# A change to a kernel

A Trainium2 kernel in raw Bass. Each change is traced through the code before it is run; then its result is given, and at the end why.

## The inputs

From the reference program:

~~~python
kernel_name = 'mk_lm_tower_d1_tok_ids768_r4_e337ef'
~~~

The reference program's inputs, by name, type and shape:

~~~text
x: int32 [2, 2048]
L0_tok_tok_table: float32 [50257, 192]
L0_tok_pos_table: float32 [16, 192]
L0_tok_carry_W: float32 [192, 192]
L0_attn_w_qkv: float32 [192, 576]
L0_attn_w_out: float32 [192, 192]
L0_ffn_v_w: float32 [192]
L0_ffn_v_b: float32 []
L0_ffn_gate_w: float32 [192, 8]
L0_ffn_gate_b: float32 [8]
L0_ffn_w1: float32 [8, 192, 768]
L0_ffn_b1: float32 [8, 768]
L0_ffn_w2: float32 [8, 768, 192]
L0_ffn_b2: float32 [8, 192]
L0_ffn_out_w: float32 [2, 192]
L0_ffn_out_b: float32 [192]
L0_ffn_bk_scale: float32 [192]
~~~

## The kernel

This version passes the check below. Parts that the changes do not touch are left out, as marked.

~~~python
import numpy as np
import concourse.bass as bass
from concourse import mybir
from contextlib import ExitStack
F32 = mybir.dt.float32
BF16 = mybir.dt.bfloat16
I32 = mybir.dt.int32
U32 = mybir.dt.uint32
ALU = mybir.AluOpType
ACT = mybir.ActivationFunctionType
AX = mybir.AxisListType
P = 128
B, S, C = 2, 2048, 192
H, D = 12, 16
E, F = 8, 768
N = B * S
CB = C - P
TB = S // P
NT = B * TB
CT = 4
CW = CT * P
NCH = N // CW
QC = S // CW
# ... lines 24 to 27 left out
ET = (2 * N + E * (P - 1)) // P
# ... lines 29 to 31 left out
FEAT_CLAMP = 10.0
# ... lines 33 to 36 left out
class Tally:
    def __init__(self, sem, base=0):
        self.sem, self.base, self.n = sem, base, 0
    def add(self, ins, k=1):
        ins.then_inc(self.sem, k)
        self.n += k
        return self.base + self.n
def ds(start, n):
    return bass.ds(start, n)
def hold(eng, sem, value):
    eng.wait_ge(sem, value)
    eng.nop(nofuse=True)
# ... lines 49 to 52 left out
        sb = lambda name, shape, dt=F32: ctx.enter_context(nc.sbuf_tensor(name, shape, dt))
        ps = lambda name, shape, dt=F32: ctx.enter_context(nc.psum_tensor(name, shape, dt))
        sem = lambda name: ctx.enter_context(nc.semaphore(name))
# ... lines 56 to 69 left out
        xa, xb = sb("x1_t_a", [P, CW]), sb("x1_t_b", [CB, CW])
# ... lines 71 to 75 left out
        loaded = sem("a_loaded")
        ids_in = sem("a_ids_in")
        gathered = [sem("a_gathered0"), sem("a_gathered1")]
# ... lines 79 to 88 left out
        xt_ready = sem("a_xt_ready")
# ... lines 90 to 99 left out
            def _(sp):
                sp.dma_start(idx[:], x.rearrange("b (p c) -> p b c", c=TB)).then_inc(ids_in, 16)
                for dst, src in ((ct_a[:], carry_t[0:P]), (ct_b[:], carry_t[P:C]), (prt_a[:], pos_rev_t[0:P]),
                                 (prt_b[:], pos_rev_t[P:C]), (wqk_a[:], w_qkv[0:P, 0:2 * C]),
                                 (wqk_b[:], w_qkv[P:C, 0:2 * C])):
                    sp.dma_start(dst, src).then_inc(loaded, 16)
                sp.dma_start(prow[:].rearrange("p c n -> p (c n)"),
                             pos_rev.rearrange("(a c) n -> a (c n)", a=1).to_broadcast([P, TB * C])).then_inc(loaded, 16)
                with sp.Fori(0, NCH) as i:
                    for m in range(3):
                        sp.wait_ge(piece1, 3 * i + m + 1)
                        sp.wait_ge(piece2, 3 * i + m + 1)
                        sp.wait_ge(piece3, 3 * i + m + 1)
                        sp.dma_start(g.qk_parts[:, P * m:P * (m + 1), ds(i * CW, CW)].rearrange("t p n -> p t n"),
                                     parts[:, m]).then_inc(stored, 16)
                    hold(sp, stored, 48 * i + 48)
# ... lines 116 to 237 left out
def attention(nc, g):
# ... lines 239 to 241 left out
    with ExitStack() as ctx:
        sb = lambda name, shape, dt=F32: ctx.enter_context(nc.sbuf_tensor(name, shape, dt))
        ps = lambda name, shape, dt=F32: ctx.enter_context(nc.psum_tensor(name, shape, dt))
        sem = lambda name: ctx.enter_context(nc.semaphore(name))
# ... lines 246 to 260 left out
        ones_made = sem("b_ones_made")
# ... lines 262 to 293 left out
        with nc.Block() as block:
            @block.sync
            def _(sp):
                load_k(sp, 0)
                load_q(sp, 0)
                load_q(sp, 1)
                load_k(sp, 1)
                load_q(sp, 2)
                load_q(sp, 3)
                with sp.Fori(1, NG - 1) as gg:
                    for r in range(QC):
                        sp.wait_ge(turn_done, gg * QC + r - 3)
                        load_q(sp, gg * QC + r)
                    load_k(sp, gg + 1)
                for r in range(QC):
                    sp.wait_ge(turn_done, (NG - 1) * QC + r - 3)
                    load_q(sp, (NG - 1) * QC + r)
# ... lines 311 to 334 left out
            def _(pe):
# ... lines 336 to 343 left out
                def sweep(i, kt, half):
                    h, t = kt // CT, kt % CT
                    pe.wait_ge(sweep_slots, i * SWEEP + 2 * kt + half + 1)
                    for c in range(2):
                        k0 = half * HALF + c * CW
                        ins = nc.tensor.matmul(ps_sweep[half][:, c * CW:(c + 1) * CW],
# ... lines 350 to 353 left out
                def mix(i, kt):
# ... lines 355 to 358 left out
                    for h in range(HG):
                        ins = nc.tensor.matmul(ps_out[32 * h:32 * (h + 1), :], vcur[:, kt, h, :], probs[:, kt % 2, h, :],
# ... lines 361 to 411 left out
            def _(act):
# ... lines 413 to 431 left out
            def _(dve):
# ... lines 433 to 445 left out
                def cut_max(i):
                    chain = Tally(neg_chain, i * 3)
# ... lines 448 to 488 left out
def mix_heads_and_gate(nc, g, w_out, gate_rows, gate_bias, w1, b1, w2, b2_rows):
    with ExitStack() as ctx:
        sb = lambda name, shape, dt=F32: ctx.enter_context(nc.sbuf_tensor(name, shape, dt))
        ps = lambda name, shape, dt=F32: ctx.enter_context(nc.psum_tensor(name, shape, dt))
        sem = lambda name: ctx.enter_context(nc.semaphore(name))
# ... lines 494 to 501 left out
        xa, xb = sb("x2_t_a", [P, CW]), sb("x2_t_b", [CB, CW])
# ... lines 503 to 506 left out
        loaded, weights_in = sem("c_loaded"), sem("c_weights_in")
        zeroed, zeros_made, sums_zeroed = sem("c_zeroed"), sem("c_zeros_made"), sem("c_sums_zeroed")
        heads_ready, mixed_out = sem("c_heads_ready"), sem("c_mixed_out")
        chained, var_ready, sd_ready = sem("c_chain"), sem("c_var_ready"), sem("c_sd_ready")
        x2_ready, turned, xt_ready = sem("c_x2_ready"), sem("c_turned"), sem("c_xt_ready")
        gated, gate_read, x2_stored = sem("c_gated"), sem("c_gate_read"), sem("c_x2_stored")
        with nc.Block() as block:
            @block.sync
            def _(sp):
# ... lines 516 to 523 left out
                sp.dma_start(g.w1_a[:], w1[:, 0:P, :].rearrange("e k f -> k e f")).then_inc(weights_in, 16)
                sp.dma_start(g.w1_b[0:CB], w1[:, P:C, :].rearrange("e k f -> k e f")).then_inc(weights_in, 16)
                sp.dma_start(g.w1_b[CB:CB + 1], b1.rearrange("(a e) f -> a e f", a=1)).then_inc(weights_in, 16)
                for e in range(E):
                    sp.dma_start(g.w2[:, e], w2[e].rearrange("(j k) n -> k j n", k=P)).then_inc(weights_in, 16)
                sp.wait_ge(zeros_made, 1)
                sp.dma_start(g.sums[0:N].rearrange("(t p) n -> p t n", p=P),
                             zeros[:].unsqueeze(1).to_broadcast([P, NT, C])).then_inc(sums_zeroed, 16)
                sp.dma_start(g.sums[N:N + P], zeros[:]).then_inc(sums_zeroed, 16)
                sp.dma_start(g.x2_rows[N:N + P], zeros[:]).then_inc(sums_zeroed, 16)
                with sp.Fori(0, NCH) as i:
                    sp.wait_ge(x2_ready, i + 1)
                    sp.dma_start(g.x2_rows[ds(i * CW, CW)].rearrange("(t p) n -> p t n", p=P), x2[:]).then_inc(x2_stored, 16)
                    hold(sp, x2_stored, 16 * i + 16)
                sp.wait_ge(sums_zeroed, 48)
                sp.wait_ge(weights_in, 16 * (4 + E))
            @block.gpsimd
            def _(pool):
                pool.memset(wo[:], 0.0).then_inc(zeroed, 1)
                pool.memset(zeros[:], 0.0).then_inc(zeros_made, 1)
            @block.scalar
            def _(act):
                with act.Fori(0, NCH) as i:
                    act.wait_ge(mixed_out, i)
                    nc.scalar.activation(heads[:], g.mixed[:, ds((i // QC) * HGS, HGS), ds((i % QC) * CW, CW)],
                                         ACT.Copy).then_inc(heads_ready, 1)
                    act.wait_ge(var_ready, i + 1)
                    nc.scalar.activation(sd[:], ve[:], ACT.Sqrt).then_inc(sd_ready, 1)
                    act.wait_ge(turned, i + 1)
                    act.wait_ge(gated, i)
                    nc.scalar.activation(xa[:], ps_ta[:], ACT.Copy).then_inc(xt_ready, 1)
                    nc.scalar.activation(xb[:], ps_tb[:], ACT.Copy).then_inc(xt_ready, 1)
            @block.tensor
            def _(pe):
                pe.wait_ge(loaded, 16 * 7)
                with pe.Fori(0, NCH) as i:
                    pe.wait_ge(heads_ready, i + 1)
                    pe.wait_ge(x2_ready, i)
                    for j in range(CT):
                        for a in range(HGS):
                            last = nc.tensor.matmul(ps_o[j // 2][:, (j % 2) * C:(j % 2 + 1) * C],
                                                    heads[:, a, j * P:(j + 1) * P], wo[:, a, :],
                                                    start=(a == 0), stop=(a == HGS - 1))
                    last.then_inc(mixed_out, 1)
                    pe.wait_ge(x2_ready, i + 1)
                    for j in range(CT):
                        nc.tensor.transpose(ps_ta[:, j * P:(j + 1) * P], x2[:, j, 0:P], g.ident[:])
                        last = nc.tensor.transpose(ps_tb[:, j * P:(j + 1) * P], x2[:, j, P:C], g.ident[:])
                    last.then_inc(turned, 1)
                    pe.wait_ge(xt_ready, 2 * i + 2)
                    pe.wait_ge(gate_read, i)
                    for j in range(CT):
                        dst = ps_l[:, j * (E + 1):(j + 1) * (E + 1)]
                        nc.tensor.matmul(dst, xa[:, j * P:(j + 1) * P], gw_a[:], start=True, stop=False)
                        last = nc.tensor.matmul(dst, xb[:, j * P:(j + 1) * P], gw_b[:], start=False, stop=True)
                    last.then_inc(gated, 1)
            @block.vector
            def _(dve):
                per_turn = 2 + 2 * CT + 1 + CT - 1
                with dve.Fori(0, NCH) as i:
                    chain = Tally(chained, i * per_turn)
# ... lines 585 to 588 left out
                    hold(dve, chain.sem, n)
# ... lines 590 to 592 left out
                    hold(dve, chain.sem, n)
                    for j in range(CT):
                        n = chain.add(nc.vector.bn_aggr(mv[:, j, :], stats[:, j, :]))
                    dve.wait_ge(chain.sem, n)
# ... lines 597 to 599 left out
                    dve.wait_ge(chain.sem, n)
                    dve.wait_ge(turned, i)
                    dve.wait_ge(x2_stored, 16 * i)
                    for j in range(CT):
                        ins = nc.vector.tensor_scalar(x2[:, j, :], g.h[:, ds(CT * i + j, 1), :]
# ... lines 605 to 608 left out
                        else:
                            ins.then_inc(x2_ready, 1)
                    assert chain.n == per_turn
                    dve.wait_ge(gated, i + 1)
                    dve.wait_ge(loaded, 16 * 7)
                    nc.vector.tensor_tensor(g.logits[:, ds(CT * i, CT), :],
                                            ps_l[:].rearrange("p (j n) -> p j n", j=CT),
                                            gb[:].unsqueeze(1).to_broadcast([P, CT, E + 1]), ALU.add).then_inc(gate_read, 1)
class Chain:
    def __init__(self, eng, sem):
        self.eng, self.sem, self.n = eng, sem, 0
    def step(self, ins):
        ins.then_inc(self.sem, 1)
        self.n += 1
        self.eng.wait_ge(self.sem, self.n)
def route(nc, g):
    with ExitStack() as ctx:
        sb = lambda name, shape, dt=F32: ctx.enter_context(nc.sbuf_tensor(name, shape, dt))
        ps = lambda name, shape, dt=F32: ctx.enter_context(nc.psum_tensor(name, shape, dt))
        sem = lambda name: ctx.enter_context(nc.semaphore(name))
# ... lines 629 to 636 left out
        before = sb("r_before", [P, P])
# ... lines 638 to 663 left out
        with nc.Block() as block:
            @block.gpsimd
            def _(pool):
                pool.iota(iota[:], [[1, P]], base=0, channel_multiplier=0,
                          allow_small_or_imprecise_dtypes=True).then_inc(const, 1)
                pool.iota(prefer[:], [[-1, E]], base=E, channel_multiplier=0,
                          allow_small_or_imprecise_dtypes=True).then_inc(const, 1)
                pool.iota(ids1[:], [[P, NT]], base=1, channel_multiplier=1,
                          allow_small_or_imprecise_dtypes=True).then_inc(const, 1)
                pool.iota(dummy[:], [[1, 1]], base=N + 1, channel_multiplier=1,
                          allow_small_or_imprecise_dtypes=True).then_inc(const, 1)
                pool.memset(before[:], 1.0).then_inc(const, 1)
                pool.memset(ones[:], 1.0).then_inc(const, 1)
                pool.memset(go_on[:], 1.0).then_inc(const, 1)
                pool.wait_ge(const, 7)
                pool.affine_select(out=before[:], in_=before[:], compare_op=ALU.is_gt, fill=0.0, base=0,
                                   pattern=[[1, P]], channel_multiplier=-1).then_inc(const, 1)
                pool.memset(go_on[:, :, 0:1], 0.0).then_inc(const, 1)
            @block.scalar
            def _(act):
                act.wait_ge(shifted, 1)
                nc.scalar.activation(ex[:], pr[:], ACT.Exp).then_inc(exped, 1)
            @block.tensor
            def _(pe):
                pe.wait_ge(const, 9)
                pe.wait_ge(picked, 1)
                mask = by_expert[:].rearrange("p e t -> p (e t)")
                nc.tensor.matmul(ps_rank[:], before[:], mask, start=True, stop=True)
                nc.tensor.matmul(ps_total[:], ones[:], mask, start=True, stop=True).then_inc(ranked, 1)
                def place(t, first=False, last=False):
                    for k in range(2):
                        pe.wait_ge(hot_ready, 2 * t + k + 1)
                        nc.tensor.matmul(ps_slots[:], hot[k][:], what[k][:].rearrange("p a j -> p (a j)"),
                                         start=(first and k == 0), stop=(last and k == 1)).then_inc(hot_slots, 1)
                place(0, first=True)
                with pe.Fori(1, NT - 1) as t:
                    place(t)
                place(NT - 1, last=True)
            @block.vector
            def _(dve):
# ... lines 704 to 708 left out
                v.tensor_tensor(pr[:], lg, wide(m[:]), ALU.subtract).then_inc(shifted, 1)
# ... lines 710 to 755 left out
                with dve.Fori(0, NT) as t:
                    for k in range(2):
# ... lines 758 to 761 left out
                        v.tensor_scalar(what[k][:, 1, :], iota[:, 0:ET], at, top[k][:, ds(t, 1)],
                                        ALU.is_equal, ALU.mult).then_inc(hot_ready, 1)
                dve.wait_ge(hot_slots, 2 + 2 * NT)
                c.step(v.tensor_copy(idf[:], ps_slots[:, 0:ET]))
                c.step(v.tensor_copy(g.slot_weight[:], ps_slots[:, ET:2 * ET]))
# ... lines 767 to 904 stand in the diff
        flip = sb("s_flip", [P, P])
        mats = sb("s_mats", [HI, P, 3, 5])
        w = sb("s_w", [HI, 2])
        num, nd = sb("s_num", [HI, 5]), sb("s_nd", [HI, 5])
        sq, norm, rnorm = sb("s_sq", [HI, 2]), sb("s_norm", [HI, 1]), sb("s_rnorm", [HI, 1])
        carry = sb("s_carry", [HI, 2, P])
        back = sb("s_back", [P, 2, B])
        win = sb("s_w_in", [P, 2, L])
        d = sb("s_d", [P, 2, TB, L])
        sqw, qw = sb("s_sq_wide", [P, 2, L]), sb("s_q_wide", [P, L])
        z = sb("s_z", [P, 2, B, TB])
# ... lines 916 to 931 stand in the diff
            @block.gpsimd
            def _(pool):
                pool.memset(flip[:], 0.0).then_inc(const, 1)
                pool.wait_ge(const, 1)
                pool.affine_select(out=flip[:], in_=flip[:], compare_op=ALU.not_equal, fill=1.0, base=-(P - 1),
                                   pattern=[[1, P]], channel_multiplier=1).then_inc(const, 1)
            @block.tensor
            def _(pe):
                pe.wait_ge(const, 2)
                pe.wait_ge(maps_made, 1)
                for s in range(2):
                    for col in range(2):
                        for ri in range(2):
                            q = (s * 2 + col) * 2 + ri
                            src = y[:, TB + s, ri, col, :]
# ... lines 947 to 959 stand in the diff
                c = Chain(dve, chained)
                logit = g.logits[:, :, E].rearrange("p (b c) -> p b c", b=B)
                for lanes, src in ((a[:, 0:B, :], logit), (a[:, B:L, :], logit[:, :, ::-1])):
                    c.step(v.tensor_scalar(lanes, src, V_MAX, -V_MAX, ALU.min, ALU.max))
# ... lines 964 to 967 left out
                for s in range(TB):
# ... lines 969 to 971 left out
                    c.step(v.tensor_tensor(t[:], t[:], y[:, s], ALU.subtract))
                    c.step(v.tensor_tensor(y[:, s + 2, 0], t[:, 0], y[:, s + 1, 1], ALU.add))
                    ins = v.tensor_tensor(y[:, s + 2, 1], t[:, 1], y[:, s + 1, 0], ALU.subtract)
                    if s < TB - 1:
# ... lines 976 to 986 stand in the diff
                    at = lambda s, col, ri: ps_m[lane, ((s * 2 + col) * 2 + ri) * P:((s * 2 + col) * 2 + ri + 1) * P]
                    for s, e0 in ((0, 0), (1, 3)):
                        for ri in range(2):
                            c.step(v.tensor_copy(mats[lane, :, 0, e0 + ri], at(s, 0, ri)))
                            c.step(v.tensor_copy(mats[lane, :, 1, e0 + ri], at(s, 1, ri)))
                        c.step(v.tensor_scalar(mats[lane, :, 2, e0], at(s, 1, 1), -1.0, None, ALU.mult))
# ... lines 993 to 1002 stand in the diff
                    m = chain.add(v.scalar_tensor_tensor(out=nd[:], in0=of(2), scalar=w[:, 1:2], in1=num[:], op0=ALU.mult, op1=ALU.add))
                    dve.wait_ge(chained, m)
                    m = chain.add(v.tensor_tensor_reduce(sq[:], nd[:, 3:5], nd[:, 3:5], 1.0, 0.0, ALU.mult, ALU.add, norm[:]))
                    dve.wait_ge(chained, m)
                    m = chain.add(v.reciprocal(rnorm[:], norm[:]))
                    dve.wait_ge(chained, m)
                    m = chain.add(v.tensor_tensor_reduce(sq[:], nd[:, 0:2], nd[:, 3:5], rnorm[:, 0:1], 0.0, ALU.mult, ALU.add, w[:, 0:1]))
                    dve.wait_ge(chained, m)
                    m = chain.add(v.tensor_tensor_reduce(sq[:], nd[:, 1:3], nd[:, 3:5], rnorm[:, 0:1], 0.0, ALU.mult, ALU.add, w[:, 1:2]))
# ... lines 1012 to 1058 stand in the diff
        part = ctx.enter_context(nc.sbuf_tensor("f_sums", [P, NCH, CT, C], F32))
        sums_in = [sem(f"f_sums_in{i}") for i in range(NCH)]
        done, stored = sem("f_done"), sem("f_stored")
        with nc.Block() as block:
            @block.sync
            def _(sp):
                for i in range(NCH):
                    sp.dma_start(part[:, i], g.sums[i * CW:(i + 1) * CW].rearrange("(t p) n -> p t n", p=P)).then_inc(sums_in[i], 16)
                for i in range(NCH):
                    b, c0 = i // QC, (i % QC) * CT
                    sp.wait_ge(done, i + 1)
                    sp.dma_start(out[b].rearrange("(p c) n -> p c n", c=TB)[:, c0:c0 + CT, :],
                                 g.h[:, i * CT:(i + 1) * CT, :]).then_inc(stored, 16)
                sp.wait_ge(stored, 16 * NCH)
            @block.vector
            def _(dve):
                for i in range(NCH):
                    dve.wait_ge(sums_in[i], 16)
                    hc = g.h[:, i * CT:(i + 1) * CT, :]
                    nc.vector.tensor_tensor(hc, hc, part[:, i], ALU.add).then_inc(done, 1)
def build(nc, x, tok_table, pos_rev, pos_rev_t, carry_t, w_qkv, w_out, gate_rows, gate_bias, w1, b1, w2, b2_rows,
# ... lines 1080 to 1082 left out
    g.x2_rows = nc.dram_tensor("x2_rows", [N + P, C], F32)
    g.sums = nc.dram_tensor("expert_sums", [N + P, C], F32)
    with ExitStack() as keep:
        sb = lambda ctx, name, shape, dt=F32: ctx.enter_context(nc.sbuf_tensor(name, shape, dt))
        g.ident = sb(keep, "ident", [P, P])
        g.h = sb(keep, "h", [P, NT, C])
        g.logits = sb(keep, "logits", [P, NT, E + 1])
        g.expert_of = sb(keep, "expert_of", [P, ET], I32)
        g.slot_token = sb(keep, "slot_token", [P, ET], I32)
        g.slot_weight = sb(keep, "slot_weight", [P, ET])
# ... lines 1093 to 1095 left out
            g.v = sb(attn, "v_all", [P, NT, C])
            embed_and_project(nc, g, x, tok_table, pos_rev, pos_rev_t, carry_t, w_qkv)
            attention(nc, g)
        g.b2 = sb(keep, "b2_all", [P, E, C])
        g.w1_a, g.w1_b = sb(keep, "w1_a", [P, E, F]), sb(keep, "w1_b", [CB + 1, E, F])
# ... lines 1101 to 1108 stand in the diff
    import concourse.bacc as _bacc
    from concourse import mybir as _mybir
    from concourse.bass_utils import run_bass_kernel_spmd as _run
    I = {k: _np.asarray(v) for k, v in inputs.items()}
    pos = I["L0_tok_pos_table"][::-1]
# ... lines 1114 to 1139 left out
~~~

## The check

Each version is built for the chip and then run in the instruction-level simulator with its race detector on. The run must end, and the outputs must be finite and agree with the reference within bounds. A version can fail by a data race, a semaphore race, a deadlock, NaN or inf, wrong values, a read of memory that it has not written, or a refusal by the build. The simulator fills memory that was never written with NaN and refuses most reads of bytes that still belong to an earlier tile.

## Change 1, to the kernel above

~~~diff
--- before.py
+++ after.py
@@ -767,138 +767,20 @@
                 c.step(v.tensor_scalar(unused[:], idf[:], 0.0, dummy[:, 0:1], ALU.is_equal, ALU.mult))
                 c.step(v.tensor_tensor(idf[:], idf[:], unused[:], ALU.add))
                 c.step(v.tensor_scalar(g.slot_token[:], idf[:], -1.0, None, ALU.add))
-def experts(nc, g):
+def experts_and_spectrum(nc, g, out_rows):
+    FT = F // P
+    L = 2 * B
+    HI = 32 + B
+    CARRY_STEPS = 3
+    CARRY_END = (P - 1) // CARRY_STEPS + 1
+    CARRY_END -= (CARRY_END + 1) % 2
+    RUN = CARRY_END + 3
+    RUN_STEPS = 2
+    RUN_END = RUN + TB // RUN_STEPS
+    ADD_TILES = 2
     with ExitStack() as ctx:
         sb = lambda name, shape, dt=F32: ctx.enter_context(nc.sbuf_tensor(name, shape, dt))
-        ps = lambda name, shape, dt=F32: ctx.enter_context(nc.psum_tensor(name, shape, dt))
         sem = lambda name: ctx.enter_context(nc.semaphore(name))
-        FT = F // P
-        ids_in, ids_out = sb("e_ids_gather", [P, 1], I32), sb("e_ids_scatter", [P, 1], I32)
-        xg = sb("e_x", [P, C])
-        xa, xb = sb("e_x_t_a", [P, P]), sb("e_x_t_b", [CB + 1, P])
-        hid, hid_t = sb("e_hidden", [P, F]), sb("e_hidden_t", [P, F])
-        y = sb("e_y", [P, C])
-        yw = sb("e_y_weighted", [P, C])
-        ps_x = ps("ps_x", [P, 2 * P])
-        ps_h = ps("ps_h", [P, 1024])
-        ps_ht = ps("ps_ht", [P, 1024])
-        ps_y = ps("ps_y", [P, C])
-        ones_made = sem("e_ones")
-        id1, id2 = sem("e_ids_gather_ready"), sem("e_ids_scatter_ready")
-        gathered, x_turned, xt_ready = sem("e_gathered"), sem("e_x_turned"), sem("e_xt_ready")
-        hidden, gelu_done, h_turned, ht_ready = sem("e_hidden_done"), sem("e_gelu"), sem("e_h_turned"), sem("e_ht_ready")
-        y_done, y_ready, yw_ready, added = sem("e_y_done"), sem("e_y_ready"), sem("e_yw_ready"), sem("e_added")
-        with nc.Block() as block:
-            @block.gpsimd
-            def _(pool):
-                pool.memset(xb[CB:CB + 1, :], 1.0).then_inc(ones_made, 1)
-                pool.wait_ge(ones_made, 1)
-                def gather(j):
-                    pool.wait_ge(x_turned, j)
-                    pool.tensor_copy(ids_in[:], g.slot_token[:, ds(j, 1)]).then_inc(id1, 1)
-                    hold(pool, id1, j + 1)
-                    pool.indirect_dma_start(out=xg[:], out_offset=None, in_=g.x2_rows[:],
-                                            in_offset=bass.IndirectOffsetOnAxis(ap=ids_in[:, 0:1], axis=0)
-                                            ).then_inc(gathered, 16)
-                def add(j):
-                    pool.wait_ge(added, 16 * j)
-                    pool.tensor_copy(ids_out[:], g.slot_token[:, ds(j, 1)]).then_inc(id2, 1)
-                    pool.wait_ge(id2, j + 1)
-                    hold(pool, yw_ready, j + 1)
-                    pool.indirect_dma_start(out=g.sums[:], in_=yw[:], in_offset=None,
-                                            out_offset=bass.IndirectOffsetOnAxis(ap=ids_out[:, 0:1], axis=0),
-                                            compute_op=ALU.add).then_inc(added, 16)
-                gather(0)
-                gather(1)
-                with pool.Fori(0, ET - 2) as j:
-                    gather(j + 2)
-                    add(j)
-                add(ET - 2)
-                add(ET - 1)
-                pool.wait_ge(added, 16 * ET)
-            @block.tensor
-            def _(pe):
-                def turn_x(j):
-                    pe.wait_ge(gathered, 16 * j + 16)
-                    pe.wait_ge(xt_ready, 2 * j)
-                    nc.tensor.transpose(ps_x[:, 0:P], xg[:, 0:P], g.ident[:])
-                    nc.tensor.transpose(ps_x[0:CB, P:2 * P], xg[:, P:C], g.ident[:]).then_inc(x_turned, 1)
-                def up(j, e):
-                    pe.wait_ge(xt_ready, 2 * j + 2)
-                    pe.wait_ge(gelu_done, j)
-                    for c0, c1 in ((0, 512), (512, F)):
-                        nc.tensor.matmul(ps_h[:, c0:c1], xa[:], g.w1_a[:, ds(e, 1), c0:c1].rearrange("p a n -> p (a n)"),
-                                         start=True, stop=False)
-                        last = nc.tensor.matmul(ps_h[:, c0:c1], xb[:],
-                                                g.w1_b[:, ds(e, 1), c0:c1].rearrange("p a n -> p (a n)"),
-                                                start=False, stop=True)
-                    last.then_inc(hidden, 1)
-                def turn_h(j):
-                    pe.wait_ge(gelu_done, j + 1)
-                    pe.wait_ge(ht_ready, j)
-                    for k in range(FT):
-                        last = nc.tensor.transpose(ps_ht[:, k * P:(k + 1) * P], hid[:, k * P:(k + 1) * P], g.ident[:])
-                    last.then_inc(h_turned, 1)
-                def down(j, e):
-                    pe.wait_ge(ht_ready, j + 1)
-                    pe.wait_ge(y_ready, j)
-                    for k in range(FT):
-                        last = nc.tensor.matmul(ps_y[:], hid_t[:, k * P:(k + 1) * P],
-                                                g.w2[:, ds(e, 1), k, :].rearrange("p a n -> p (a n)"),
-                                                start=(k == 0), stop=(k == FT - 1))
-                    last.then_inc(y_done, 1)
-                expert = lambda j: pe.value_load(g.expert_of[0:1, ds(j, 1)], min_val=0, max_val=E - 1)
-                pe.wait_ge(ones_made, 1)
-                turn_x(0)
-                up(0, expert(0))
-                turn_x(1)
-                turn_h(0)
-                with pe.Fori(1, ET - 1) as j:
-                    up(j, expert(j))
-                    turn_x(j + 1)
-                    down(j - 1, expert(j - 1))
-                    turn_h(j)
-                up(ET - 1, expert(ET - 1))
-                down(ET - 2, expert(ET - 2))
-                turn_h(ET - 1)
-                down(ET - 1, expert(ET - 1))
-            @block.scalar
-            def _(act):
-                def copy_x(j):
-                    act.wait_ge(x_turned, j + 1)
-                    act.wait_ge(hidden, j)
-                    nc.scalar.activation(xa[:], ps_x[:, 0:P], ACT.Copy).then_inc(xt_ready, 1)
-                    nc.scalar.activation(xb[0:CB, :], ps_x[0:CB, P:2 * P], ACT.Copy).then_inc(xt_ready, 1)
-                def gelu(j):
-                    act.wait_ge(hidden, j + 1)
-                    act.wait_ge(h_turned, j)
-                    nc.scalar.activation(hid[:], ps_h[:, 0:F], ACT.Gelu_apprx_tanh).then_inc(gelu_done, 1)
-                copy_x(0)
-                with act.Fori(0, ET - 1) as j:
-                    gelu(j)
-                    copy_x(j + 1)
-                gelu(ET - 1)
-            @block.vector
-            def _(dve):
-                with dve.Fori(0, ET) as j:
-                    dve.wait_ge(h_turned, j + 1)
-                    dve.wait_ge(y_done, j)
-                    nc.vector.tensor_copy(hid_t[:], ps_ht[:, 0:F]).then_inc(ht_ready, 1)
-                    e = dve.value_load(g.expert_of[0:1, ds(j, 1)], min_val=0, max_val=E - 1)
-                    dve.wait_ge(y_done, j + 1)
-                    dve.wait_ge(yw_ready, j)
-                    nc.vector.tensor_tensor(y[:], ps_y[:], g.b2[:, ds(e, 1), :].rearrange("p a n -> p (a n)"),
-                                            ALU.add).then_inc(y_ready, 1)
-                    dve.wait_ge(y_ready, j + 1)
-                    dve.wait_ge(added, 16 * j)
-                    nc.vector.tensor_scalar(yw[:], y[:], g.slot_weight[:, ds(j, 1)], None, ALU.mult).then_inc(yw_ready, 1)
-def spectral(nc, g, out_rows):
-    with ExitStack() as ctx:
-        sb = lambda name, shape, dt=F32: ctx.enter_context(nc.sbuf_tensor(name, shape, dt))
-        ps = lambda name, shape, dt=F32: ctx.enter_context(nc.psum_tensor(name, shape, dt))
-        sem = lambda name: ctx.enter_context(nc.semaphore(name))
-        L = 2 * B
-        HI = 32 + B
         a = sb("s_a", [P, L, TB])
         y = sb("s_y", [P, TB + 2, 2, 2, L])
         t = sb("s_t", [P, 2, 2, L])
@@ -916,16 +798,13 @@
         z2, zn = sb("s_z_sq", [P, 2, B, TB]), sb("s_z_norm", [P, B, TB])
         rows = sb("s_rows", [P, 4, C])
         rows_s = sb("s_rows_scaled", [P, 3, C])
-        ps_m = ps("ps_mats", [HI, 1024])
-        ps_w, ps_wb = ps("ps_carry", [P, 2, B]), ps("ps_carry_back", [P, 2, B])
-        ps_f = ps("ps_flip", [P, 2 * B])
         const, loaded = sem("s_const"), sem("s_loaded")
         chained = sem("s_chain")
         maps_made, maps_turned, carried, carry_back, back_read, flipped = (
             sem("s_maps_made"), sem("s_maps_turned"), sem("s_carried"), sem("s_carry_back"), sem("s_back_read"),
             sem("s_flipped"))
         finished = sem("s_finished")
-        with nc.Block() as block:
+        with nc.psum_tensor("ps_mats", [HI, 1024], F32) as ps_m, nc.Block() as block:
             @block.sync
             def _(sp):
                 sp.dma_start(rows[:].rearrange("p a n -> p (a n)"), out_rows.to_broadcast([P, 4 * C])).then_inc(loaded, 16)
@@ -947,13 +826,6 @@
                             nc.tensor.matmul(ps_m[0:B, q * P:(q + 1) * P], src[:, 0:B], g.ident[:], start=True, stop=True)
                             last = nc.tensor.matmul(ps_m[32:32 + B, q * P:(q + 1) * P], src[:, B:L], flip[:], start=True, stop=True)
                 last.then_inc(maps_turned, 1)
-                pe.wait_ge(carried, 1)
-                for ri in range(2):
-                    nc.tensor.matmul(ps_w[:, ri, :], carry[0:B, ri, :], g.ident[0:B, 0:B], start=True, stop=True)
-                    last = nc.tensor.matmul(ps_wb[:, ri, :], carry[32:32 + B, ri, :], g.ident[32:32 + B, 32:32 + B], start=True, stop=True)
-                last.then_inc(carry_back, 1)
-                pe.wait_ge(back_read, 1)
-                nc.tensor.matmul(ps_f[:], flip[:], back[:].rearrange("p r b -> p (r b)"), start=True, stop=True).then_inc(flipped, 1)
             @block.vector
             def _(dve):
                 v = nc.vector
@@ -976,11 +848,14 @@
                         c.step(ins)
                     else:
                         ins.then_inc(maps_made, 1)
-                c.step(v.memset(mats[:], 1.0))
                 c.step(v.memset(w[:], 0.0))
                 c.step(v.memset(num[:], 1.0))
                 c.step(v.memset(nd[:], 1.0))
+                c.step(v.memset(mats[:], 1.0))
                 c.step(v.memset(carry[:], 0.0))
+                dve.wait_ge(loaded, 16)
+                c.step(v.tensor_tensor(rows_s[:], rows[:, 0:3], rows[:, 3:4].to_broadcast([P, 3, C]), ALU.mult))
+                c.step(v.tensor_tensor(g.b2[:], g.b2[:], rows_s[:, 2:3].to_broadcast([P, E, C]), ALU.add))
                 dve.wait_ge(maps_turned, 1)
                 for p0 in (0, 32):
                     lane = slice(p0, p0 + B)
@@ -993,10 +868,157 @@
                         c.step(v.tensor_copy(mats[lane, :, 2, e0 + 1], at(s, 1, 0)))
                     for k in range(3):
                         c.step(v.tensor_scalar(mats[lane, :, k, 2], mats[lane, :, k, 0], -1.0, None, ALU.mult))
-                per_turn = 7
-                base = c.n
-                with dve.Fori(0, P - 1) as n:
-                    chain = Tally(chained, base + n * per_turn)
+                g.chained_to = c.n
+        ids_in = [sb(f"e_ids_gather{r}", [P, 1], I32) for r in range(2)]
+        ids_out = [sb(f"e_ids_scatter{r}", [P, 1], I32) for r in range(2)]
+        xg = [sb(f"e_x{r}", [P, C]) for r in range(2)]
+        xa, xb = sb("e_x_t_a", [P, P]), sb("e_x_t_b", [CB + 1, P])
+        hid, hid_t = sb("e_hidden", [P, F]), sb("e_hidden_t", [P, F])
+        yt = sb("e_y", [P, C])
+        yw = sb("e_y_weighted", [P, C])
+        ps = lambda name, shape, dt=F32: ctx.enter_context(nc.psum_tensor(name, shape, dt))
+        ps_x = ps("ps_x", [P, 2 * P])
+        ps_h = ps("ps_h", [P, 1024])
+        ps_ht = ps("ps_ht", [P, 1024])
+        ps_y = ps("ps_y", [P, C])
+        ps_c, ps_cb = ps("ps_carry", [P, 2, 2 * B]), ps("ps_carry_back", [P, 2 * B])
+        ones_made = sem("e_ones")
+        id1, id2 = sem("e_ids_gather_ready"), sem("e_ids_scatter_ready")
+        gathered = [sem(f"e_gathered{r}") for r in range(2)]
+        x_turned, xt_ready = sem("e_x_turned"), sem("e_xt_ready")
+        hidden, gelu_done, h_turned, ht_ready = sem("e_hidden_done"), sem("e_gelu"), sem("e_h_turned"), sem("e_ht_ready")
+        y_done, y_ready, yw_ready, added = sem("e_y_done"), sem("e_y_ready"), sem("e_yw_ready"), sem("e_added")
+        with nc.Block() as block:
+            @block.gpsimd
+            def _(pool):
+                pool.memset(xb[CB:CB + 1, :], 1.0).then_inc(ones_made, 1)
+                pool.wait_ge(ones_made, 1)
+                def gather(j, r):
+                    if not isinstance(j, int) or j >= 2:
+                        pool.wait_ge(x_turned, j - 1)
+                    pool.tensor_copy(ids_in[r][:], g.slot_token[:, ds(j, 1)]).then_inc(id1, 1)
+                    hold(pool, id1, j + 1)
+                    pool.indirect_dma_start(out=xg[r][:], out_offset=None, in_=g.x2_rows[:],
+                                            in_offset=bass.IndirectOffsetOnAxis(ap=ids_in[r][:, 0:1], axis=0)
+                                            ).then_inc(gathered[r], 16)
+                def add(j, r):
+                    pool.wait_ge(added, 16 * j)
+                    pool.tensor_copy(ids_out[r][:], g.slot_token[:, ds(j, 1)]).then_inc(id2, 1)
+                    pool.wait_ge(id2, j + 1)
+                    hold(pool, yw_ready, j + 1)
+                    pool.indirect_dma_start(out=g.sums[:], in_=yw[:], in_offset=None,
+                                            out_offset=bass.IndirectOffsetOnAxis(ap=ids_out[r][:, 0:1], axis=0),
+                                            compute_op=ALU.add).then_inc(added, 16)
+                for j in range(3):
+                    gather(j, j % 2)
+                with pool.Fori(0, (ET - 3) // 2) as k:
+                    for r in range(2):
+                        j = k * 2 + 1 + r
+                        gather(j + 2, (1 + r) % 2)
+                        add(j - 1, r)
+                for j in range(ET - 3, ET):
+                    add(j, j % 2)
+                pool.wait_ge(added, 16 * ET)
+            @block.tensor
+            def _(pe):
+                def turn_x(j, r):
+                    pe.wait_ge(gathered[r], (j - r) * 8 + 16)
+                    pe.wait_ge(xt_ready, 2 * j)
+                    nc.tensor.transpose(ps_x[:, 0:P], xg[r][:, 0:P], g.ident[:])
+                    nc.tensor.transpose(ps_x[0:CB, P:2 * P], xg[r][:, P:C], g.ident[:]).then_inc(x_turned, 1)
+                def up(j):
+                    e = pe.value_load(g.expert_of[0:1, ds(j, 1)], min_val=0, max_val=E - 1)
+                    pe.wait_ge(xt_ready, 2 * j + 2)
+                    pe.wait_ge(gelu_done, j)
+                    for c0, c1 in ((0, 512), (512, F)):
+                        nc.tensor.matmul(ps_h[:, c0:c1], xa[:], g.w1_a[:, ds(e, 1), c0:c1].rearrange("p a n -> p (a n)"),
+                                         start=True, stop=False)
+                        last = nc.tensor.matmul(ps_h[:, c0:c1], xb[:],
+                                                g.w1_b[:, ds(e, 1), c0:c1].rearrange("p a n -> p (a n)"),
+                                                start=False, stop=True)
+                    last.then_inc(hidden, 1)
+                def turn_h(j):
+                    pe.wait_ge(gelu_done, j + 1)
+                    pe.wait_ge(ht_ready, j)
+                    for k in range(FT):
+                        last = nc.tensor.transpose(ps_ht[:, k * P:(k + 1) * P], hid[:, k * P:(k + 1) * P], g.ident[:])
+                    last.then_inc(h_turned, 1)
+                def down(j):
+                    e = pe.value_load(g.expert_of[0:1, ds(j, 1)], min_val=0, max_val=E - 1)
+                    pe.wait_ge(ht_ready, j + 1)
+                    pe.wait_ge(y_ready, j)
+                    for k in range(FT):
+                        last = nc.tensor.matmul(ps_y[:], hid_t[:, k * P:(k + 1) * P],
+                                                g.w2[:, ds(e, 1), k, :].rearrange("p a n -> p (a n)"),
+                                                start=(k == 0), stop=(k == FT - 1))
+                    last.then_inc(y_done, 1)
+                def tile(j, r):
+                    up(j)
+                    turn_x(j + 1, 1 - r)
+                    down(j - 1)
+                    turn_h(j)
+                pe.wait_ge(ones_made, 1)
+                turn_x(0, 0)
+                up(0)
+                turn_x(1, 1)
+                turn_h(0)
+                with pe.Fori(0, (CARRY_END - 1) // 2) as k:
+                    tile(k * 2 + 1, 1)
+                    tile(k * 2 + 2, 0)
+                tile(CARRY_END, 1)
+                tile(CARRY_END + 1, 0)
+                pe.wait_ge(carried, 1)
+                for ri in range(2):
+                    nc.tensor.matmul(ps_c[:, 0, ri * B:(ri + 1) * B], carry[0:B, ri, :], g.ident[0:B, 0:B], start=True, stop=True)
+                    last = nc.tensor.matmul(ps_cb[:, ri * B:(ri + 1) * B], carry[32:32 + B, ri, :],
+                                            g.ident[32:32 + B, 32:32 + B], start=True, stop=True)
+                last.then_inc(carry_back, 1)
+                tile(CARRY_END + 2, 1)
+                pe.wait_ge(back_read, 1)
+                nc.tensor.matmul(ps_c[:, 1, :], flip[:], back[:].rearrange("p r b -> p (r b)"),
+                                 start=True, stop=True).then_inc(flipped, 1)
+                with pe.Fori(0, (ET - 1 - RUN) // 2) as k:
+                    tile(k * 2 + RUN, 0)
+                    tile(k * 2 + RUN + 1, 1)
+                assert (ET - 1 - RUN) % 2 == 0 and RUN % 2 == 0
+                up(ET - 1)
+                down(ET - 2)
+                turn_h(ET - 1)
+                down(ET - 1)
+            @block.scalar
+            def _(act):
+                with act.Fori(0, ET) as j:
+                    act.wait_ge(hidden, j + 1)
+                    act.wait_ge(h_turned, j)
+                    nc.scalar.activation(hid[:], ps_h[:, 0:F], ACT.Gelu_apprx_tanh).then_inc(gelu_done, 1)
+            @block.vector
+            def _(dve):
+                v = nc.vector
+                def copy_x(j):
+                    dve.wait_ge(x_turned, j + 1)
+                    dve.wait_ge(hidden, j)
+                    v.tensor_copy(xa[:], ps_x[:, 0:P]).then_inc(xt_ready, 1)
+                    v.tensor_copy(xb[0:CB, :], ps_x[0:CB, P:2 * P]).then_inc(xt_ready, 1)
+                def copy_h(j):
+                    dve.wait_ge(h_turned, j + 1)
+                    dve.wait_ge(y_done, j)
+                    v.tensor_copy(hid_t[:], ps_ht[:, 0:F]).then_inc(ht_ready, 1)
+                def weigh(j):
+                    e = dve.value_load(g.expert_of[0:1, ds(j, 1)], min_val=0, max_val=E - 1)
+                    dve.wait_ge(y_done, j + 1)
+                    dve.wait_ge(yw_ready, j)
+                    v.tensor_tensor(yt[:], ps_y[:], g.b2[:, ds(e, 1), :].rearrange("p a n -> p (a n)"),
+                                    ALU.add).then_inc(y_ready, 1)
+                    dve.wait_ge(y_ready, j + 1)
+                    dve.wait_ge(added, 16 * j)
+                    v.tensor_scalar(yw[:], yt[:], g.slot_weight[:, ds(j, 1)], None, ALU.mult).then_inc(yw_ready, 1)
+                def tile(j):
+                    copy_x(j + 1)
+                    weigh(j - 1)
+                    copy_h(j)
+                chain_base = g.chained_to
+                def carry_step(n):
+                    chain = Tally(chained, chain_base + n * 7)
                     of = lambda k: mats[:, ds(n, 1), k, :].rearrange("p a e -> p (a e)")
                     m = chain.add(v.scalar_tensor_tensor(out=num[:], in0=of(1), scalar=w[:, 0:1], in1=of(0), op0=ALU.mult, op1=ALU.add))
                     dve.wait_ge(chained, m)
@@ -1012,47 +1034,84 @@
                     dve.wait_ge(chained, m)
                     m = chain.add(v.tensor_copy(carry[:, :, ds(n + 1, 1)].rearrange("p r a -> p (r a)"), w[:]))
                     dve.wait_ge(chained, m)
-                    assert chain.n == per_turn
-                c.n = base + per_turn * (P - 1)
+                    return m
+                run_base = chain_base + 7 * (P - 1) + 2
+                def run_step(s):
+                    chain = Tally(chained, run_base + s * 7)
+                    def then(ins):
+                        dve.wait_ge(chained, chain.add(ins))
+                    re, im = (d[:, ri, ds(s, 1), :].rearrange("p a l -> p (a l)") for ri in range(2))
+                    then(v.tensor_tensor(re, a[:, :, ds(s, 1)].rearrange("p l a -> p (l a)"), win[:, 0, :], ALU.subtract))
+                    then(v.tensor_scalar(im, win[:, 1, :], -1.0, -1.0, ALU.mult, ALU.add))
+                    both = d[:, :, ds(s, 1), :].rearrange("p r a l -> p r (a l)")
+                    then(v.tensor_tensor(sqw[:], both, both, ALU.mult))
+                    then(v.tensor_tensor(qw[:], sqw[:, 0, :], sqw[:, 1, :], ALU.add))
+                    then(v.reciprocal(qw[:], qw[:]))
+                    then(v.tensor_tensor(win[:, 0, :], re, qw[:], ALU.mult))
+                    then(v.scalar_tensor_tensor(out=win[:, 1, :], in0=im, scalar=-1.0, in1=qw[:], op0=ALU.mult, op1=ALU.mult))
+                def features(c):
+                    for ri in range(2):
+                        c.step(v.tensor_tensor(z[:, ri], d[:, ri, :, 0:B].rearrange("p s b -> p b s"),
+                                               d[:, ri, ::-1, B:L].rearrange("p s b -> p b s"), ALU.add))
+                    c.step(v.tensor_tensor(z[:, 0], z[:, 0], a[:, 0:B, :], ALU.subtract))
+                    c.step(v.tensor_scalar(z[:, 1], z[:, 1], 1.0, None, ALU.add))
+                    c.step(v.tensor_tensor(z2[:], z[:], z[:], ALU.mult))
+                    c.step(v.tensor_tensor(zn[:], z2[:, 0], z2[:, 1], ALU.add))
+                    c.step(v.reciprocal(zn[:], zn[:]))
+                    c.step(v.tensor_tensor(z[:, 0], z[:, 0], zn[:], ALU.mult))
+                    c.step(v.scalar_tensor_tensor(out=z[:, 1], in0=z[:, 1], scalar=-1.0, in1=zn[:], op0=ALU.mult, op1=ALU.mult))
+                    c.step(v.tensor_scalar(z[:], z[:], FEAT_CLAMP, -FEAT_CLAMP, ALU.min, ALU.max))
+                def add_features(k):
+                    zf = z[:].rearrange("p r b c -> p r (b c)")
+                    for ri in range(2):
+                        if ri:
+                            dve.wait_ge(finished, (2 * k + 1) * ADD_TILES)
+                        for q in range(ADD_TILES):
+                            tt = k * ADD_TILES + q
+                            hr = g.h[:, ds(tt, 1), :].rearrange("p a n -> p (a n)")
+                            v.scalar_tensor_tensor(out=hr, in0=rows_s[:, ri, :], scalar=zf[:, ri, ds(tt, 1)], in1=hr,
+                                                   op0=ALU.mult, op1=ALU.add).then_inc(finished, 1)
+                copy_x(0)
+                copy_x(1)
+                copy_h(0)
+                with dve.Fori(1, CARRY_END) as j:
+                    copy_x(j + 1)
+                    carry_step((j - 1) * CARRY_STEPS)
+                    weigh(j - 1)
+                    copy_h(j)
+                    for q in range(1, CARRY_STEPS):
+                        carry_step((j - 1) * CARRY_STEPS + q)
+                tile(CARRY_END)
+                n = 0
+                for n in range((CARRY_END - 1) * CARRY_STEPS, P - 1):
+                    carry_step(n)
                 v.memset(sq[:], 0.0).then_inc(carried, 1)
+                c = Chain(dve, chained)
+                c.n = chain_base + 7 * (P - 1)
+                tile(CARRY_END + 1)
                 dve.wait_ge(carry_back, 1)
-                c.step(v.tensor_copy(win[:, :, 0:B], ps_w[:]))
-                v.tensor_copy(back[:], ps_wb[:]).then_inc(back_read, 1)
+                c.step(v.tensor_copy(win[:, :, 0:B], ps_c[:, 0, :].rearrange("p (r b) -> p r b", r=2)))
+                v.tensor_copy(back[:], ps_cb[:].rearrange("p (r b) -> p r b", r=2)).then_inc(back_read, 1)
+                tile(CARRY_END + 2)
                 dve.wait_ge(flipped, 1)
-                c.step(v.tensor_copy(win[:, :, B:L], ps_f[:].rearrange("p (r b) -> p r b", r=2)))
-                for s in range(TB):
-                    re, im = d[:, 0, s, :], d[:, 1, s, :]
-                    c.step(v.tensor_tensor(re, a[:, :, s], win[:, 0, :], ALU.subtract))
-                    c.step(v.tensor_scalar(im, win[:, 1, :], -1.0, -1.0, ALU.mult, ALU.add))
-                    if s < TB - 1:
-                        c.step(v.tensor_tensor(sqw[:], d[:, :, s, :], d[:, :, s, :], ALU.mult))
-                        c.step(v.tensor_tensor(qw[:], sqw[:, 0, :], sqw[:, 1, :], ALU.add))
-                        c.step(v.reciprocal(qw[:], qw[:]))
-                        c.step(v.tensor_tensor(win[:, 0, :], re, qw[:], ALU.mult))
-                        c.step(v.scalar_tensor_tensor(out=win[:, 1, :], in0=im, scalar=-1.0, in1=qw[:], op0=ALU.mult, op1=ALU.mult))
-                for ri in range(2):
-                    c.step(v.tensor_tensor(z[:, ri], d[:, ri, :, 0:B].rearrange("p s b -> p b s"),
-                                           d[:, ri, ::-1, B:L].rearrange("p s b -> p b s"), ALU.add))
-                c.step(v.tensor_tensor(z[:, 0], z[:, 0], a[:, 0:B, :], ALU.subtract))
-                c.step(v.tensor_scalar(z[:, 1], z[:, 1], 1.0, None, ALU.add))
-                c.step(v.tensor_tensor(z2[:], z[:], z[:], ALU.mult))
-                c.step(v.tensor_tensor(zn[:], z2[:, 0], z2[:, 1], ALU.add))
-                c.step(v.reciprocal(zn[:], zn[:]))
-                c.step(v.tensor_tensor(z[:, 0], z[:, 0], zn[:], ALU.mult))
-                c.step(v.scalar_tensor_tensor(out=z[:, 1], in0=z[:, 1], scalar=-1.0, in1=zn[:], op0=ALU.mult, op1=ALU.mult))
-                c.step(v.tensor_scalar(z[:], z[:], FEAT_CLAMP, -FEAT_CLAMP, ALU.min, ALU.max))
-                dve.wait_ge(loaded, 16)
-                c.step(v.tensor_tensor(rows_s[:], rows[:, 0:3], rows[:, 3:4].to_broadcast([P, 3, C]), ALU.mult))
-                c.step(v.tensor_tensor(g.h[:], g.h[:], rows_s[:, 2:3].to_broadcast([P, NT, C]), ALU.add))
-                with dve.Fori(0, NT) as tt:
-                    hr = g.h[:, ds(tt, 1), :].rearrange("p a n -> p (a n)")
-                    zf = z[:].rearrange("p r b c -> p r (b c)")
-                    v.scalar_tensor_tensor(out=hr, in0=rows_s[:, 0, :], scalar=zf[:, 0, ds(tt, 1)], in1=hr,
-                                           op0=ALU.mult, op1=ALU.add).then_inc(finished, 1)
-                    dve.wait_ge(finished, 2 * tt + 1)
-                    v.scalar_tensor_tensor(out=hr, in0=rows_s[:, 1, :], scalar=zf[:, 1, ds(tt, 1)], in1=hr,
-                                           op0=ALU.mult, op1=ALU.add).then_inc(finished, 1)
-                    dve.wait_ge(finished, 2 * tt + 2)
+                c.step(v.tensor_copy(win[:, :, B:L], ps_c[:, 1, :].rearrange("p (r b) -> p r b", r=2)))
+                assert c.n == run_base
+                with dve.Fori(RUN, RUN_END) as j:
+                    tile(j)
+                    for q in range(RUN_STEPS):
+                        run_step((j - RUN) * RUN_STEPS + q)
+                c.n = run_base + 7 * TB
+                tile(RUN_END)
+                features(c)
+                sets = NT // ADD_TILES
+                with dve.Fori(RUN_END + 1, ET - 1) as j:
+                    tile(j)
+                    add_features(j - (RUN_END + 1))
+                weigh(ET - 2)
+                copy_h(ET - 1)
+                for k in range(ET - 1 - (RUN_END + 1), sets):
+                    add_features(k)
+                weigh(ET - 1)
 def finish(nc, g, out):
     with ExitStack() as ctx:
         sem = lambda name: ctx.enter_context(nc.semaphore(name))
@@ -1101,8 +1160,7 @@
         g.w2 = sb(keep, "w2_all", [P, E, F // P, C])
         mix_heads_and_gate(nc, g, w_out, gate_rows, gate_bias, w1, b1, w2, b2_rows)
         route(nc, g)
-        spectral(nc, g, out_rows)
-        experts(nc, g)
+        experts_and_spectrum(nc, g, out_rows)
         finish(nc, g, out)
 def kernel(**inputs):
     import numpy as _np
~~~

### Trace

1. Hunks in order.
- Hunk 1: removes `experts`; `spectral` becomes `experts_and_spectrum` with new constants.
- Hunk 2: drops `ps_w`, `ps_wb`, `ps_f`; `ps_m` is scoped to the first block.
- Hunk 3: the PE's carry and flip matmuls leave the first block.
- Hunk 4: memsets reordered; `rows_s` made early; row 2 added to `g.b2` in place of `g.h`.
- Hunk 5: a second block with doubled `ids_in`, `ids_out`, `xg`, `gathered`; new `ps_c`, `ps_cb`; `copy_x` moves from ACT to DVE; new PE and pool loops.
- Hunk 6: carry, run and feature steps are interleaved with expert tiles; `add_features` uses `finished`.
- Hunk 7: one call replaces two.

2. Constants. ET = (8192 + 1016)//128 = 71. CARRY_END = 127//3 + 1 = 43, minus 44 % 2 = 0, so 43. RUN = 46, RUN_END = 54, sets = 16. The assert gives (70 − 46) % 2 = 0 and 46 % 2 = 0, so it holds.

3. PSUM. The second block holds ps_x 1 bank, ps_h 2, ps_ht 2, ps_y 1, ps_c 1, ps_cb 1: 8 banks if each is rounded to a bank, with `ps_m` freed. That fits exactly. SBUF now holds both phases: `mats` 7680 B, `hid` and `hid_t` 6 KiB, a few KiB more. The left-out lines prevent a total.

4. Pool loop counts. The prologue gathers 0, 1, 2. `Fori(0, 34)` gives j = 1..68, so gathers 3..70 and adds 0..67. The tail adds 68, 69, 70. All 71 tiles are covered. `id1` counts follow j in order.

5. Pool slot parity. `j = k * 2 + 1 + r` and `gather(j + 2, (1 + r) % 2)`: k=0, r=0 gathers tile 3 into slot 1; r=1 gathers tile 4 into slot 0. The slot equals tile % 2. `add(j - 1, r)`: tile 0 slot 0, tile 1 slot 1, also consistent.

6. Does a gather overwrite `xg[r]` too early? `gather(j)` waits `x_turned >= j - 1`, meaning turns 0..j−2 are complete, and tile j−2 was the last reader of that slot. Turn j−2 itself waited on gather j−2 in full, so `ids_in[r]` has been consumed too. On the PE, `(j - r) * 8 + 16` gives 16 for j=0, 16 for j=1, 32 for j=2, 576 for j=70, which is the 36th gather of slot 0. Each slot has one DMA in flight on its own semaphore, which closes the partial-count question.

7. PE tiles. The first loop runs 21 trips: tiles 1..42, r = j % 2. Then `tile(43, 1)`, `tile(44, 0)`, `tile(45, 1)`, then 12 trips for 46..69. `turn_x(j + 1, 1 - r)` has the right parity, the last being turn 70 in slot 0. The tail does up 70, down 69, turn_h 70, down 70.

8. DVE tiles. Loop j = 1..42, then 43, 44, 45, loop 46..53, tile 54, loop 55..69, then weigh 69, copy_h 70, weigh 70. `copy_x` covers 0..70, `weigh` 0..70, `copy_h` 0..70.

9. Is there a cycle? PE tile j: up(j) needs copy_x(j), from DVE tile j−1. turn_x(j+1) needs gather j+1, and xt_ready ≥ 2j+2. DVE tile j: copy_x(j+1) needs turn j+1 and hidden ≥ j+1, both from earlier in PE tile j. weigh(j−1) needs down(j−1) and `added >= 16*(j-1)`, so add j−2. In pool order, add(j−2) follows gather(j+1), which needs turn j−1, already done. Gather(j+1) follows add(j−3), which needs weigh(j−3), two DVE tiles back. Every wait points backwards. Prologue: gather 2 needs turn 0, which needs only gather 0.

10. Cross waits. `carried` comes after DVE tile 43, which needs PE tile 43; the PE waits after tile 44. PE tile 44 needs copy_x(44), copy_h(43), weigh(42): all in DVE tile 43 or before. turn_h(44) needs ht_ready ≥ 44, from copy_h(43). DVE tile 44 needs only PE tile 44, then waits `carry_back`. PE tile 45 needs DVE tile 44; then it waits `back_read`, given before DVE tile 45. `flipped` is waited after DVE tile 45. No cycle forms.

11. Bank sharing in `ps_c`. The flip matmul writes `ps_c[:, 1, :]` in the bank DVE read for `win[:, :, 0:B]`. That copy is a `c.step`, complete before the `back` copy increments `back_read`, on which the PE waits. The row tiles 0 and 32 write separate tensors, `ps_c` and `ps_cb`, so separate banks; by the Trainium skill's "PSUM — Partial Sum Buffer" page different row tiles are not able to access one bank at the same time.

12. `chained` counts. Carry steps: (j−1)·3+q covers 0..125; the tail range(126, 127) adds 126. The two adds visible in the diff and the five between them make 7 per step. After them c.n = base + 889, plus two steps equals `run_base`. Run steps cover s = 0..15, each 7, so c.n = run_base + 112. No other increment of `chained` lies between. The extra work at s = 15 only updates `win`; im ≤ −1 − win is expected non-zero as in earlier steps, so the reciprocal stays finite. `g.chained_to` is read while tracing the second block, after it was set.

13. `v.memset(sq)` follows the last carry step, which ends in a wait on the `carry` copy, so `carried` covers `carry`.

14. `add_features(k)`: k = 0..14 in the loop, range(15, 16) gives 15. Each call makes 4 increments. The ri=1 wait is (2k+1)·2 = 4k+2: k=0 gives 2, k=15 gives 62, exactly both ri=0 writes. Calls touch disjoint tiles 2k, 2k+1. The dropped trailing wait leaves two increments outstanding into the next call; the DVE queue is strict FIFO per the PSUM page, and all increments come from it. The last writes to `g.h` are read in `finish`, across the block end.

15. `copy_x` on DVE: `xa` rewrite waits `hidden >= j`; `ps_x` rewrite waits `xt_ready >= 2j`. `xb` row 64 stays the pool's ones. With both readers on DVE, no ACT/DVE bank pair arises; ACT alone reads `ps_h`. `hid_t`, `yt`, `yw` keep their waits.

16. The value change. Row 2 was added once to every token. Now it enters through `g.b2` and is scaled by `slot_weight`, summed over the token's two slots. That equals the row only if the two weights sum to 1. The lines computing `top[k]` are left out, as is the load of `g.b2`, which lies in an earlier block. The printed code takes a softmax `ex` over all experts and does not show a renormalisation. Unused slots point at rows N+p, which `finish` never reads.

17. Forecast. No deadlock, count error or unordered access was found in the printed lines. The riskiest new access is the flip matmul into `ps_c`, closed by `pe.wait_ge(back_read, 1)`. The remaining risk is the bias fold of step 16, wrong values if the top-two weights are not normalised, followed by space. A pass is expected.

Verdict before the run: it passes the check (chance of passing: 66 in 100).

### Result

The version passed the check.

## Why change 1 passed

A near version failed with a data race:

~~~text
PsumBankConflict: PSUM bank conflict (core 0): PE WRITE(ps_carry) and the earlier PE WRITE(ps_carry) both use PSUM bank 6, partitions 0-31, and nothing orders them: the earlier instruction is PE instruction #5951 and engine PE is only synchronized with PE instructions through #5936. PSUM collision: two Tensor Engine matmuls from different row tiles (stationary operands at SBUF partitions 0 and 32, tiling mode 32x128) write the same PSUM bank quadrant (partitions 0-127 and 0-127) without ordering. The PE array runs different row tiles of one tiling mode concurrently; on trn2 this is NRT error 1004 (PSUM_COLLISION) at 4 or more fp32 columns per matmul and silently wrong sums at 1-2 columns.
[cut]
~~~

From that version to this one:

~~~diff
--- before.py
+++ after.py
@@ -882,5 +882,5 @@
         ps_ht = ps("ps_ht", [P, 1024])
         ps_y = ps("ps_y", [P, C])
-        ps_c = ps("ps_carry", [P, 3, 2 * B])
+        ps_c, ps_cb = ps("ps_carry", [P, 2, 2 * B]), ps("ps_carry_back", [P, 2 * B])
         ones_made = sem("e_ones")
         id1, id2 = sem("e_ids_gather_ready"), sem("e_ids_scatter_ready")
@@ -971,10 +971,10 @@
                 for ri in range(2):
                     nc.tensor.matmul(ps_c[:, 0, ri * B:(ri + 1) * B], carry[0:B, ri, :], g.ident[0:B, 0:B], start=True, stop=True)
-                    last = nc.tensor.matmul(ps_c[:, 1, ri * B:(ri + 1) * B], carry[32:32 + B, ri, :],
+                    last = nc.tensor.matmul(ps_cb[:, ri * B:(ri + 1) * B], carry[32:32 + B, ri, :],
                                             g.ident[32:32 + B, 32:32 + B], start=True, stop=True)
                 last.then_inc(carry_back, 1)
                 tile(CARRY_END + 2, 1)
                 pe.wait_ge(back_read, 1)
-                nc.tensor.matmul(ps_c[:, 2, :], flip[:], back[:].rearrange("p r b -> p (r b)"),
+                nc.tensor.matmul(ps_c[:, 1, :], flip[:], back[:].rearrange("p r b -> p (r b)"),
                                  start=True, stop=True).then_inc(flipped, 1)
                 with pe.Fori(0, (ET - 1 - RUN) // 2) as k:
@@ -1092,8 +1092,8 @@
                 dve.wait_ge(carry_back, 1)
                 c.step(v.tensor_copy(win[:, :, 0:B], ps_c[:, 0, :].rearrange("p (r b) -> p r b", r=2)))
-                v.tensor_copy(back[:], ps_c[:, 1, :].rearrange("p (r b) -> p r b", r=2)).then_inc(back_read, 1)
+                v.tensor_copy(back[:], ps_cb[:].rearrange("p (r b) -> p r b", r=2)).then_inc(back_read, 1)
                 tile(CARRY_END + 2)
                 dve.wait_ge(flipped, 1)
-                c.step(v.tensor_copy(win[:, :, B:L], ps_c[:, 2, :].rearrange("p (r b) -> p r b", r=2)))
+                c.step(v.tensor_copy(win[:, :, B:L], ps_c[:, 1, :].rearrange("p (r b) -> p r b", r=2)))
                 assert c.n == run_base
                 with dve.Fori(RUN, RUN_END) as j:
~~~

The riskiest place is the carry loop behind `pe.wait_ge(carried, 1)`. It issues `nc.tensor.matmul(ps_c[:, 0, ri * B:(ri + 1) * B], carry[0:B, ri, :], ...)` and then a matmul on `carry[32:32 + B, ri, :]`, with no wait between them. Their stationary operands start at partitions 0 and 32, so they are different row tiles.

The deciding rule comes from the message and from the Trainium skill's "PSUM — Partial Sum Buffer": different row tiles of one tiling mode must not write the same bank and quadrant at the same time, and queue order does not separate them.

The line that keeps this version right is `ps_c, ps_cb = ps("ps_carry", [P, 2, 2 * B]), ps("ps_carry_back", [P, 2 * B])`. The partition-32 matmul writes `ps_cb`, a tensor of its own, as `ps_wb` was before the change. The pass shows no conflict between the two. Counting 1 + 2 + 2 + 1 + 1 + 1 gives 8 banks.

The near version wrote both results into one `ps_carry` tensor, at `ps_c[:, 0, ...]` and `ps_c[:, 1, ...]`. The message reports two PE writes to `ps_carry` in bank 6, from row tiles 0 and 32. Each matmul writes B = 2 columns, the range for which the message gives silently wrong sums on trn2 (not run on a chip).

The flip matmul still shares `ps_c`, and `pe.wait_ge(back_read, 1)` orders it.

The trace in hindsight. Step 11 decided it: row tiles 0 and 32 write separate tensors. Step 17 ranked the flip matmul riskiest, while the near run failed on the row-tile pair.

False steps:
- Step 10, "DVE tile 44 needs only PE tile 44": `weigh(43)` also waits `added >= 688`, the pool's add 42.
- Step 9, "needs only gather 0": `pe.wait_ge(ones_made, 1)` comes first.
- Step 12, "only updates `win`": `sqw` and `qw` are written too.

Steps 3 (SBUF total) and 16 (weights, "over all experts") rested on left-out lines, and step 12's finite reciprocal was a guess. The pass settles space and the bias fold for these inputs. No printed line reads `win` after s = 15, so the result of that last reciprocal does not reach the outputs.

To carry over. When a merge of phases packs small PSUM outputs together to fit 8 banks, check the start partition of each matmul's stationary operand.
